# A change to a kernel

A Trainium2 kernel in raw Bass. Each change is traced through the code before it is run; then its result is given, and at the end why.

## The inputs

The reference program's inputs, by name, type and shape:

~~~text
L0_attn_hidden_states: float32 [8, 512, 128]
L0_attn_in_proj_w: float32 [512, 128]
L0_attn_conv_w: float32 [256, 1, 4]
L0_attn_conv_b: float32 [256]
L0_attn_x_proj_w: float32 [96, 256]
L0_attn_dt_proj_w: float32 [256, 64]
L0_attn_dt_proj_b: float32 [256]
L0_attn_dt_ln_w: float32 [64]
L0_attn_b_ln_w: float32 [16]
L0_attn_c_ln_w: float32 [16]
L0_attn_A_log: float32 [256, 16]
L0_attn_D: float32 [256]
L0_attn_out_proj_w: float32 [128, 256]
L0_ffn_gate_w: float32 [8, 128]
L0_ffn_gate_b: float32 [8]
L0_ffn_expert_bias: float32 [8]
L0_ffn_w1: float32 [8, 128, 512]
L0_ffn_b1: float32 [8, 512]
L0_ffn_w2: float32 [8, 512, 128]
L0_ffn_b2: float32 [8, 128]
L1_attn_Wq: float32 [128, 128]
L1_attn_bq: float32 [128]
L1_attn_Wk: float32 [128, 128]
L1_attn_bk: float32 [128]
L1_attn_Wv: float32 [128, 128]
L1_attn_bv: float32 [128]
L1_attn_Wo: float32 [128, 128]
L1_attn_bo: float32 [128]
L1_ffn_w_gate: int32 [384, 128]
L1_ffn_w_up: int32 [384, 128]
L1_ffn_w_down: int32 [128, 384]
~~~

## The kernel

This version passes the check below. Parts that the changes do not touch are left out, as marked.

~~~python
from contextlib import ExitStack
import numpy as np
import concourse.bass as bass
from concourse import mybir
F32 = mybir.dt.float32
BF16 = mybir.dt.bfloat16
I32 = mybir.dt.int32
U32 = mybir.dt.uint32
ALU = mybir.AluOpType
ACT = mybir.ActivationFunctionType
AX_X = mybir.AxisListType.X
P = 128
B, L, H = 8, 512, 128
NT = L // P
I, N, R, KC = 256, 16, 64, 4
NH = I // P
E, FF = 8, 512
FC = FF // P
HEADS, HD = 16, 8
WIN = 32
GQ = 32
G = L // GQ
KW = GQ + 2 * WIN
RG = 4
HID = 384
HC = HID // P
LN_EPS = 1e-5
RMS_EPS = 1e-6
NEG = -1e30
XW = R + 2 * N
TT = B * NT
MG = 4
NM = -(-(TT + E - 1) // MG) * MG
PACK = {}
_at = 0
for _name, _width in (("in_proj", 2 * I), ("x_proj", NH * XW), ("out_proj", NH * H), ("dt_proj", I),
                      ("wq", H), ("wk", H), ("wv", H), ("wo", H), ("conv_w", NH * KC), ("conv_b", NH),
                      ("dt_b", NH), ("a_log", NH * N), ("d", NH), ("gate_w", E), ("bq", 1), ("bk", 1),
                      ("bv", 1), ("bo_row", H), ("ln_row", XW), ("gate_b", E),
                      ("expert_b", E), ("ident", P), ("band", 3 * KW), ("heads", RG),
                      ("expert_no", E), ("rms_n", 3), ("below", P), ("tile_at", NM)):
    PACK[_name] = (_at, _at + _width)
    _at += _width
PACK_W = _at
ROUTE_SLOTS, ROUTE_TILES = 22, 25
RING = 4
MOE_BANKS = 3
WX_RING = 5
WX_B1, WX_W2, WX_B2 = FF, FF + FC, FF + FC + FC * H
WX = WX_B2 + H
CONSTS, FFN_CONSTS = 19, 21
DVE_C = 4
MOE_AT = 4
SLOTS = 28
ATTN_AT = 10
FFN_AT = {12: 0, 16: 1, 20: 2}
PRE_AT = {0: ["xnT"], 1: ["hs0"], 2: ["hs1"], 3: ["zg0"], 4: ["conv1", "sg0"], 5: ["conv2", "zg1"], 6: ["conv3", "sg1"], 8: ["th1"], 9: ["xdbl"], 10: ["ss"], 12: ["xdr"], 13: ["bc"], 15: ["dtT"], 18: ["dtp0"], 19: ["drl0", "dtp1"], 21: ["drl1"], 22: ["de"], 23: ["dw"], 24: ["dln"], 25: ["dt"], 26: ["dtu"], 27: ["start"], 7: ["th0"]}
LAYER1_AT = {0: ["out"], 1: ["x1"], 2: ["ln_a"], 3: ["ln_b"], 4: ["q", "k"], 5: ["v0", "v1"], 6: ["v2", "v3"], 27: ["rden"]}
FINISH_AT = {0: ["rdT"], 5: ["avg"], 6: ["attnT"], 7: ["fin"], 8: ["y_out"]}
EDGE = [("attn", "y_end"), ("finish", "rdT"), ("pre", "xnT"), ("attn", "gated"), ("attn", "out")]
LAG = {"pre": -1, "scan": 0, "attn": 1, "late": 2, "finish": 2}
def plan():
    def of(kind, slot):
        for lane, at in (("late", slot + SLOTS), ("attn", slot)):
            for g in range(G):
                begin = ATTN_AT + 1 * g // 1
                if at == begin + {"scores": 0, "exp": 1, "values": 2}[kind] and (kind != "values" or g % 2):
                    yield lane, g
    slots = []
    for slot in range(SLOTS):
        units = []
        n = -(-4 * slot // 7)
        n = n if 7 * n // 4 == slot and n < N else None
        if slot == 0:
            units += [(lane, name, 0) for lane, name in EDGE]
        units += [(lane, "exp", g) for lane, g in of("exp", slot)]
        units += [(lane, "values", g) for lane, g in of("values", slot)]
        units += [(lane, "scores", g) for lane, g in of("scores", slot)]
        if n is not None and (slot or ("scan", "step") not in EDGE):
            units.append(("scan", "step", n))
        units += [(lane, "averages", g) for lane, g in of("values", slot)]
        if n is not None:
            units.append(("scan", "sum", n))
        units += [(lane, "rowmax", g) for lane, g in of("scores", slot)]
        units += [(lane, "turn", g) for lane, g in of("exp", slot)]
        for lane, at in (("finish", FINISH_AT), ("attn", LAYER1_AT), ("pre", PRE_AT)):
            for name in at.get(slot, []):
                if (lane, name) not in EDGE:
                    units.append((lane, name, 0))
        if slot == 10:
            units.append(("scan", "rows", 0))
        if slot in FFN_AT:
            units.append(("attn", "ffn", FFN_AT[slot]))
        if n is not None:
            units.append(("scan", "spread", n))
        slots.append(units)
    return slots
PLAN_AT = plan()
PLAN = [unit for units in PLAN_AT for unit in units]
LEAD = [("stats", 0), ("stats", 1), ("norm", 0), ("stats", 2), ("norm", 1)]
def early():
    at = {}
    def put(turn, slot, *units):
        at.setdefault((turn, slot), []).extend(units)
    for k in range(B):
        if k + 3 < B:
# ... lines 107 to 110 left out
        if k > 0:
            put(-1, k, ("gate", k - 1))
    put(-1, B, ("gate", B - 1))
    put(-1, B + 1, ("pick", 0))
    put(-1, B + 2, ("count", 0))
# ... lines 116 to 118 left out
    for m in range(NM + 2):
        slot = MOE_AT + m * (SLOTS - MOE_AT) // (NM + 2)
        if m >= 2:
            put(0, slot, ("add", m - 2))
        if m + 1 < NM:
            put(0, slot, ("xt", m + 1))
        if m < NM:
            put(0, slot, ("up", m))
        if 1 <= m <= NM:
            put(0, slot, ("down", m - 1))
    put(1, 0, ("clear", 0), ("rows", 0))
    return at
EARLY_AT = early()
L0_USES = [n for lane, n, k in PLAN if lane == "pre" and n in ("xnT", "hs0", "hs1", "zg0", "zg1", "th0", "th1",
                                                                "xdbl", "dtT", "dtp0", "dtp1")]
L1_TURN = []
for _lane, _n, _k in PLAN:
    if _lane in ("attn", "late", "finish"):
        _keys = {"scores": [f"s{_k}"], "turn": [f"pT{_k}"], "values": [f"o{_k // 2}"],
                 "ffn": [f"gate{_k}", f"up{_k}"], "ln_b": ["xnT"]}.get(
                     _n, [_n] if _n in ("out", "q", "k", "v0", "v1", "v2", "v3", "rdT", "fin") else [])
        L1_TURN += [(LAG[_lane], _key) for _key in _keys]
L1_BANK = {"out": 0, "xnT": 1, "q": 0, "k": 1, "v0": 2, "v1": 0, "v2": 1, "v3": 2, "rdT": 2, "fin": 0,
           **{f"s{k}": k % 2 for k in range(G)}, **{f"pT{k}": k % 2 for k in range(G)},
           **{f"o{k}": 2 for k in range(G // 2)}, **{f"gate{k}": 2 for k in range(HC)},
           **{f"up{k}": (1, 1, 1)[k] for k in range(HC)}}
L1_AT = {_key: (_lag, _i) for _i, (_lag, _key) in enumerate(L1_TURN)}
L0_N = len(L0_USES)
assert L0_N == 11 and len(L1_AT) == len(L1_TURN) == 56
def l1_before(b, key, bank=None):
    lag, at = L1_AT[key]
    uses = [(q, i) for i, (q, other) in enumerate(L1_TURN) if bank is None or L1_BANK[other] == bank]
    if isinstance(b, int):
        return sum(0 <= turn - q < B and (turn < b + lag or i < at) for turn in range(1, b + lag + 1) for q, i in uses)
    first, second = sum(q == 1 for q, i in uses), sum(q == 2 for q, i in uses)
    return b * (first + second) + (first + second) * lag - first - 2 * second + sum(i < at for q, i in uses)
def program(nc, hidden, pack, wx_d, ffn_d, xn_d, xs_d, ys_d, bc_d, rd_d, out):
    ctx = ExitStack()
    with ctx:
        def sb(name, shape, dt=F32):
            return ctx.enter_context(nc.sbuf_tensor(name, shape, dt))
        def bank(name):
            return ctx.enter_context(nc.psum_tensor(name, [P, 512], F32))
        def sem(name):
            return ctx.enter_context(nc.semaphore(name))
        pk = sb("pk", [P, PACK_W])
        def pc(name, rows=P):
            a, z = PACK[name]
            return pk[0:rows, a:z]
        ffn = sb("ffn", [P, 3, HID])
        identb = sb("identb", [P, P], BF16)
        bandb = sb("bandb", [P, 3, RG, KW], BF16)
        belowb = sb("belowb", [P, P], BF16)
        onesb = sb("onesb", [P, P], BF16)
# ... lines 173 to 242 left out
        qbd = sb("qbd", [P, G, RG, GQ])
        kT = sb("kT", [P, RG, L + 2 * WIN])
        vw_all = sb("vw", [P, G, RG, HD * 4])
        vw = vw_all[0:KW]
        nmax = sb("nmax", [P, G, RG])
        pexp = [sb(f"pexp{k}", [P, RG, KW]) for k in range(2)]
        pT_all = sb("pT", [P, 4, RG * P])
        pT = [pT_all[0:KW, k, :] for k in range(4)]
# ... lines 251 to 253 left out
        o_all = sb("o_all", [P, 4, G, GQ])
# ... lines 255 to 281 left out
        work1 = bank("work1_l1")
        dBu = ctx.enter_context(nc.psum_tensor("dBu", [P, NH, L], F32))
# ... lines 284 to 298 left out
        s_free0 = sem("bank0_free")
        s_full1 = sem("work_l1_full")
        s_free1 = [sem(f"bank1_{k}_free") for k in range(3)]
        s_xa = [sem(f"xa{k}_in") for k in range(4)]
# ... lines 303 to 325 left out
        s_bc3 = sem("bc_steps")
        s_dab = sem("dt_abs_ready")
        s_de = sem("dt_exp_ready")
        s_dw = sem("dt_w_ready")
        s_dc = sem("dt_c_ready")
        s_dln = sem("dt_ln_ready")
        s_dt = sem("dt_ready")
        s_dtu = sem("dtu_ready")
        s_bcd = sem("bc_rows_stored")
        s_bcr = [sem(f"bc_ring{k}_in") for k in range(RING)]
        s_dA, s_dBu, s_h, s_hc = sem("dA_ready"), sem("dBu_ready"), sem("h_ready"), sem("hc_ready")
        s_ys = sem("y_summed")
        s_yg = sem("yg_ready")
        s_bias = sem("bias_steps")
        s_stat1, s_rstd1, s_xn1 = sem("stats1_ready"), sem("rstd1_ready"), sem("xn1_ready")
        s_nmax, s_rden, s_fth = sem("nmax_ready"), sem("rden_ready"), sem("ffn_tanh_ready")
        s_own, s_rdst, s_rdin = sem("own_head_rows_in"), sem("rden_stored"), sem("rden_rows_in")
        s_avg, s_attnT = sem("averages_ready"), sem("attnT_ready")
        block = ctx.enter_context(nc.Block())
        def seq(dram, b):
            if isinstance(b, int):
                return dram[b, :, :].rearrange("(j p) d -> p j d", p=P)
            return dram[bass.ds(b, 1), :, :].rearrange("o (j p) d -> p (o j) d", p=P)
        def tiles(dram, i):
            if isinstance(i, int):
                return dram[i, :, :, :].rearrange("j p d -> p j d")
            return dram[bass.ds(i, 1), :, :, :].rearrange("o j p d -> p (o j) d")
        def full0(eng, b, key):
            eng.wait_ge(s_full0, b * L0_N + L0_USES.index(key) + 1)
        def take0(eng, b, key):
            before(eng, s_free0, b * L0_N + L0_USES.index(key))
        def done0(eng, b, key):
            eng.wait_ge(s_free0, b * L0_N + L0_USES.index(key) + 1)
        def w1k(key):
            return bank1[L1_BANK[key]]
        def free1(key):
            return s_free1[L1_BANK[key]]
        def full1(eng, b, key):
            eng.wait_ge(s_full1, l1_before(b, key) + 1)
        def take1(eng, b, key):
            before(eng, free1(key), l1_before(b, key, L1_BANK[key]))
        def done1(eng, b, key):
            if not isinstance(b, int) or b >= 0:
                eng.wait_ge(free1(key), l1_before(b, key, L1_BANK[key]) + 1)
        def take1_after(eng, b, key, *read):
            take1(eng, b, key)
            for k in range(3):
                last = max([L1_AT[r] + (r,) for r in read if L1_BANK[r] == k != L1_BANK[key]], default=None)
                if last:
                    done1(eng, b, last[2])
        def before(eng, s, n):
            if isinstance(n, int) and n <= 0:
                return
            eng.wait_ge(s, n)
        def iterations(eng, body):
            for it in range(-1, B + 2):
                body(it, it % 2)
        def units(it):
            for slot in range(SLOTS):
                for lane, name, k in PLAN_AT[slot]:
                    b = it - LAG[lane]
                    if name == "rows" and isinstance(b, int) and b == 0:
                        b = B
                    if not isinstance(b, int) or 0 <= b < B:
                        yield name, k, b, LAG[lane] % 2
                if isinstance(it, int):
                    for name, k in EARLY_AT.get((it, slot), []):
                        yield name, k, 0, 0
        @block.sync
        def _(sp):
            def x_load(k):
                sp.dma_start(xa[k % 4], seq(hidden, k)).then_inc(s_xa[k % 4], 16)
# ... lines 398 to 403 left out
            def weights(m):
                e = sp.value_load(tile_e[0:1, m:m + 1], min_val=0, max_val=E - 1)
                sp.dma_start(wx[m % WX_RING], wx_d[:, bass.ds(e, 1), :].rearrange("p o c -> p (o c)")).then_inc(
                    s_wx[m % WX_RING], 16)
            def early(name, k):
# ... lines 409 to 428 left out
                elif name == "xt":
                    r = k // MG
                    if k % MG == MG - 1 and r + 2 < NM // MG:
                        sp.wait_ge(s_xgT, k + 1)
                        sp.dma_start(xg[r % 2], tiles(xs_d, r + 2)).then_inc(s_xg[r % 2], 16)
                elif name == "add":
                    r = k // MG
                    if k + WX_RING < NM or k % MG == MG - 1:
                        sp.wait_ge(s_myc, k + 1)
                    if k + WX_RING < NM:
# ... lines 439 to 441 left out
            def bc_rows(b, n):
                before(sp, s_hc, b * N + n - RING + 1)
                rows = bc_d[b:b + 1].rearrange("o (k n) t -> o n k t", k=2)
                sp.dma_start(bcr[n % RING][:], rows[:, n, :, :].to_broadcast([P, 2, L])).then_inc(s_bcr[n % RING], 16)
            def body(it, par):
                for name, k, b, odd in units(it):
                    early(name, k)
                    if name == "dtT":
                        done0(sp, b, "dtT")
                        sp.dma_start(bc_d[b], dtT[R:XW, :]).then_inc(s_bcd, 16)
                    if name == "start":
                        sp.wait_ge(s_bcd, b * 16 + 16)
                        for n in range(RING - 1):
                            bc_rows(b, n)
                    if name == "spread" and k + RING - 1 < N:
                        bc_rows(b, k + RING - 1)
                    if name == "xnT" and (not isinstance(b, int) or b + 1 < B):
                        full0(sp, b, "xnT")
                        sp.wait_ge(s_xast[b + 1], 16)
                        sp.dma_start(x_in[:], seq(xn_d, b + 1)).then_inc(s_xin, 16)
                    if name == "rdT":
                        done1(sp, b, f"gate{HC - 1}")
                        done1(sp, b, f"o{G // 2 - 1}")
                        for r in range(RG):
                            for h in range(4):
                                q = slice(32 * r + HD * h, 32 * r + HD * h + HD)
                                sp.dma_start(o_own[q, :], o_all[q, h, :, :].rearrange("p g q -> p (g q)")).then_inc(s_own, 16)
                        done1(sp, b, "rdT")
                        for r in range(RG):
                            rows = rd_d[b, r] if isinstance(b, int) else rd_d[bass.ds(b, 1), r].rearrange("o h g q -> (o h) g q")
                            sp.dma_start(rows.rearrange("h g q -> g h q"), rdenT[r * G:(r + 1) * G, :, :]).then_inc(s_rdst, 16)
                        sp.wait_ge(s_rdst, b * 64 + 64)
                        before(sp, s_out, b * 16)
                        rows = rd_d[b:b + 1] if isinstance(b, int) else rd_d[bass.ds(b, 1)]
                        sp.dma_start(rd_rows, rows.rearrange("o r h g q -> (o r h) (g q)").unsqueeze(1).to_broadcast(
                            [RG * 4, HD, L])).then_inc(s_rdin, 16)
                    if name == "y_out":
                        done1(sp, b, "fin")
                        sp.dma_start(seq(out, b), y_out[:]).then_inc(s_out, 16)
                    if name == "rows":
                        done1(sp, b - 1, "out")
                        sp.dma_start(x_res[:], seq(hidden, b)).then_inc(s_xres, 16)
            for name, k in LEAD:
# ... lines 485 to 489 left out
        def _(dve):
# ... lines 491 to 500 left out
            def stats_of(k):
                dve.wait_ge(s_xa[k % 4], k // 4 * 16 + 16)
                s = k % 2 * NT
                for j in range(NT):
                    v.bn_stats(stats[:, s + j, :], xa[k % 4][:, j, :]).then_inc(s_astat, 1)
                dve.wait_ge(s_astat, k * 9 + 4)
                before(dve, s_arstd, k - 1)
                v.memset(tick[:], 0.0)
                for j in range(NT):
                    v.bn_aggr(mv[:, s + j, :], stats[:, s + j, :]).then_inc(s_astat, 1)
                dve.wait_ge(s_astat, k * 9 + 8)
                v.tensor_scalar(var_e[:, s:s + NT], mv[:, s:s + NT, 1], LN_EPS, None, ALU.add).then_inc(s_astat, 1)
            def norm_of(k):
                dve.wait_ge(s_arstd, k + 1)
                s = k % 2 * NT
                for j in range(NT):
                    v.tensor_scalar(xna[k][:, j, :], xa[k % 4][:, j, :], mv[:, s + j, 0:1], rstd[:, s + j:s + j + 1],
                                    ALU.subtract, ALU.mult).then_inc(s_axn, 1)
# ... lines 519 to 524 left out
            v.tensor_scalar(pk[:, a + I:a + 2 * I], pk[:, a + I:a + 2 * I], 0.5, None, ALU.mult).then_inc(s_const, 1)
            v.tensor_copy(identb[:], pc("ident")).then_inc(s_const, 1)
            v.tensor_copy(bandb[:], pc("band").rearrange("p (v k) -> p v k", v=3).unsqueeze(2)
                          .to_broadcast([P, 3, RG, KW])).then_inc(s_const, 1)
            v.tensor_copy(belowb[:], pc("below")).then_inc(s_const, 1)
            for h in range(NH):
                v.tensor_scalar(diag_d[:, h, :], pc("ident"), pc("d")[:, h:h + 1], None, ALU.mult).then_inc(s_const, 1)
            v.tensor_tensor(gate_row[:], pc("gate_b"), pc("expert_b"), ALU.add).then_inc(s_const, 1)
            v.tensor_scalar(q_scale[:], pc("heads"), float(HD) ** -0.5, None, ALU.mult).then_inc(s_const, 1)
# ... lines 534 to 542 left out
            def routed(ins):
                route_no[0] += 1
                ins.then_inc(s_route, 1)
                dve.wait_ge(s_route, route_no[0])
            def pick():
                dve.wait_ge(s_agate, B)
                dve.wait_ge(s_zero, 16)
                routed(v.tensor_tensor(logits, gates_bank, gate_row[:].unsqueeze(1).to_broadcast([P, TT, E]), ALU.add))
                routed(v.tensor_reduce(lmax[:], logits, AX_X, ALU.max))
                routed(v.tensor_tensor(leq, logits, lmax[:].unsqueeze(2).to_broadcast([P, TT, E]), ALU.is_equal))
                routed(v.scalar_tensor_tensor(lcand, leq, -100.0, pc("expert_no").unsqueeze(1).to_broadcast([P, TT, E]),
                                              ALU.mult, ALU.add))
                routed(v.tensor_reduce(lmax[:], lcand, AX_X, ALU.min))
                routed(v.tensor_tensor(onehot[:], lcand, lmax[:].unsqueeze(2).to_broadcast([P, TT, E]), ALU.is_equal))
# ... lines 557 to 581 left out
            def early(name, k):
# ... lines 583 to 597 left out
                elif name == "clear":
                    v.memset(kT[:], 0.0).then_inc(s_clear, 1)
                    v.memset(bias_rows[:], 0.0).then_inc(s_bias, 1)
                    v.tensor_scalar(bias_rest[:], pc("bo_row"), 1.0, None, ALU.mult).then_inc(s_bias, 1)
# ... lines 602 to 609 left out
            def times_b(n, b, par):
                if n == 0:
                    dve.wait_ge(s_dtu, b + 1)
                dve.wait_ge(s_bcr[n % RING], (b * (N // RING) + n // RING) * 16 + 16)
                before(dve, s_h, b * N + n)
                v.tensor_tensor(dBu[:], dtu[par], bcr[n % RING][:, 0:1, :].to_broadcast([P, NH, L]),
                                ALU.mult).then_inc(s_dBu, 1)
# ... lines 617 to 637 left out
            def conv(k, b):
                tap = (1, 0, 2, 3)[k]
                for h in range(NH):
                    if k == 1:
                        dve.wait_ge(s_tap, b * NH + h + 1)
                        done0(dve, b, f"hs{h}")
                    else:
                        dve.wait_ge(s_conv, b * NH * (KC - 1) + (k - 2) * NH + h + 1)
                    v.scalar_tensor_tensor(z[k % 2][:, h, :], hs[:, h, tap:tap + L],
                                           half_c[:, h * KC + tap:h * KC + tap + 1], z[(k - 1) % 2][:, h, :],
                                           ALU.mult, ALU.add).then_inc(s_conv, 1)
            def pre(name, b, par):
# ... lines 650 to 672 left out
                elif name == "xdr":
# ... lines 674 to 676 left out
                    for k, (a, w) in enumerate(((0, R), (R, N), (R + N, N))):
                        last = v.tensor_tensor(xdr[:, :, a:a + w], xd[:, :, a:a + w],
                                               rr[:, :, k:k + 1].to_broadcast([P, NT, w]), ALU.mult)
                        last.then_inc(s_free0 if k == 2 else s_xdr, 1)
                elif name in ("drl0", "drl1"):
                    h = int(name[3:])
# ... lines 683 to 705 left out
            def layer1(name, k, b, par):
                if name == "gated":
                    dve.wait_ge(s_ys, b * (N + 1) + N + 1)
                    for h in range(NH):
                        v.tensor_tensor(dtu[par][:, h, :], y_bank[h][:], sg[par][:, h, :], ALU.mult).then_inc(s_yg, 1)
                elif name == "x1":
                    full1(dve, b, "out")
                    dve.wait_ge(s_moe, b * 16 * NT + 16 * NT)
                    v.tensor_tensor(x1r[par][:], x_res[:], w1k("out")[:].rearrange("p (j d) -> p j d", d=H),
                                    ALU.add).then_inc(free1("out"), 1)
                elif name == "ln_a":
                    done1(dve, b, "out")
                    before(dve, s_xn1, b * NT)
                    for j in range(NT):
                        v.bn_stats(stats1[:, j, :], x1r[par][:, j, :]).then_inc(s_stat1, 1)
                    dve.wait_ge(s_stat1, b * 10 + 4)
                    v.memset(tick[:], 0.0)
                    for j in range(NT):
                        v.bn_aggr(mv1[:, j, :], stats1[:, j, :]).then_inc(s_stat1, 1)
                    dve.wait_ge(s_stat1, b * 10 + 8)
                    v.tensor_scalar(var1[:], mv1[:, :, 1], LN_EPS, None, ALU.add).then_inc(s_stat1, 1)
                    v.tensor_scalar(shift1[:], mv1[:, :, 0], -1.0, None, ALU.mult).then_inc(s_stat1, 1)
                elif name == "rowmax":
                    full1(dve, b, f"s{k}")
                    v.tensor_reduce(nmax[:, k, :], w1k(f"s{k}")[:, 0:RG * KW].rearrange("p (r k) -> p r k", r=RG),
                                    AX_X, ALU.max, negate=True).then_inc(s_nmax, 1)
                elif name == "rden":
                    done1(dve, b, f"s{G - 1}")
                    if not isinstance(b, int) or b >= 1:
                        full1(dve, b - 1, "rdT")
                    v.reciprocal(rden[:], den[:]).then_inc(s_rden, 1)
                elif name == "ffn":
                    dve.wait_ge(s_fth, b * HC + k + 1)
                    v.scalar_tensor_tensor(fsg[:], fth[:], 1.0, w1k(f"gate{k}")[:], ALU.add,
                                           ALU.mult).then_inc(free1(f"gate{k}"), 1)
                    full1(dve, b, f"up{k}")
                    done1(dve, b, f"gate{k}")
                    v.tensor_tensor(fh[:, k, :], fsg[:], w1k(f"up{k}")[:], ALU.mult).then_inc(free1(f"up{k}"), 1)
                elif name == "y_out":
                    before(dve, s_out, b * 16)
                    full1(dve, b, "fin")
                    v.tensor_tensor(y_out[:], x1r[par][:], w1k("fin")[:].rearrange("p (j d) -> p j d", d=H),
                                    ALU.add).then_inc(free1("fin"), 1)
            def body(it, par):
                for name, k, b, odd in units(it):
# ... lines 751 to 764 left out
        def _(act):
# ... lines 766 to 787 left out
            def decays(n, b, par):
                if n == 0:
                    act.wait_ge(s_dt, b + 1)
                before(act, s_h, b * N + n - 1)
                for h in range(NH):
                    s.activation(dA[n % 2][:, h, 1:L], dt[par][:, h, 1:L], ACT.Exp,
                                 scale=neg_a[:, h, n:n + 1]).then_inc(s_dA, 1)
            def pre(name, b, par):
                if name == "xnT":
                    full0(act, b, name)
                    s.copy(xnT[:], bank0[:]).then_inc(s_free0, 1)
                elif name in ("hs0", "hs1"):
                    h = int(name[2:])
                    full0(act, b, name)
                    before(act, s_conv, b * NH * (KC - 1))
                    s.activation(z[0][:, h, :], bank0[:], ACT.Identity, bias=half_c[:, NH * KC + h:NH * KC + h + 1],
                                 scale=half_c[:, h * KC + 1:h * KC + 2]).then_inc(s_tap, 1)
                    s.copy(hs[:, h, 1:1 + L], bank0[:]).then_inc(s_free0, 1)
                elif name in ("zg0", "zg1"):
                    h = int(name[2:])
# ... lines 808 to 820 left out
                elif name == "dtT":
                    full0(act, b, name)
                    before(act, s_bcd, b * 16)
                    s.copy(dtT[:], bank0[0:XW, :]).then_inc(s_free0, 1)
                elif name in ("dtp0", "dtp1"):
                    h = int(name[3:])
# ... lines 827 to 837 left out
            def layer1(name, k, b, par):
                if name == "ln_b":
                    act.wait_ge(s_rstd1, b * 2 + 2)
                    for j in range(NT):
                        s.activation(xn1[:, j, :], x1r[par][:, j, :], ACT.Identity, bias=shift1[:, j:j + 1],
                                     scale=rstd1[:, j:j + 1]).then_inc(s_xn1, 1)
                    full1(act, b, "xnT")
                    s.copy(xn1T[:, WIN:WIN + L], w1k("xnT")[:]).then_inc(free1("xnT"), 1)
                elif name == "q":
                    full1(act, b, name)
                    q = w1k(name)[:].rearrange("p (g q) -> p g q", q=GQ)
                    for r in range(RG):
                        last = s.activation(qbd[:, :, r, :], q, ACT.Identity, bias=q_bias[:, r:r + 1],
                                            scale=q_scale[:, r:r + 1])
                    last.then_inc(free1(name), 1)
                elif name == "k":
                    full1(act, b, name)
                    if isinstance(b, int) and b == 0:
                        act.wait_ge(s_clear, 1)
                    for r in range(RG):
                        q = slice(32 * r, 32 * r + 32)
                        last = s.activation(kT[q, r, WIN:WIN + L], w1k(name)[q, :], ACT.Identity, bias=pc("bk")[q, :])
                    last.then_inc(free1(name), 1)
                elif name in ("v0", "v1", "v2", "v3"):
                    j = int(name[1:])
                    full1(act, b, name)
                    s.copy(vw[:, 4 * j:4 * j + 4, :, :],
                           w1k(name)[0:KW, :].rearrange("p (g r d) -> p g r d", g=4, r=RG)).then_inc(free1(name), 1)
                elif name == "exp":
                    act.wait_ge(s_nmax, b * G + k + 1)
                    if k >= 2:
                        full1(act, b, f"pT{k - 2}")
                    elif not isinstance(b, int) or b >= 1:
                        full1(act, b - 1, f"pT{G - 2 + k}")
                    if k == 0:
                        before(act, s_rden, b)
                    for r in range(RG):
                        last = s.activation(pexp[k % 2][:, r, :], w1k(f"s{k}")[:, r * KW:(r + 1) * KW], ACT.Exp,
                                            bias=nmax[:, k, r:r + 1], accum_out=den[:, r, k:k + 1])
                    last.then_inc(free1(f"s{k}"), 1)
                elif name == "turn":
                    full1(act, b, f"pT{k}")
                    s.copy(pT[k % 4][:], w1k(f"pT{k}")[0:KW, :]).then_inc(free1(f"pT{k}"), 1)
                elif name == "ffn":
                    full1(act, b, f"gate{k}")
                    s.activation(fth[:], w1k(f"gate{k}")[:], ACT.Tanh).then_inc(s_fth, 1)
                    if k == HC - 1:
                        s.preload_act_table_set("natural_log_exp_and_others")
                elif name == "averages":
                    key = f"o{k // 2}"
                    full1(act, b, key)
                    if k == 1:
                        before(act, s_own, b * 256)
                    s.copy(o_all[:, :, k - 1:k + 1, :].rearrange("p h g q -> p g h q"),
                           w1k(key)[:, 0:2 * P].rearrange("p (g h q) -> p g h q", g=2, h=4)).then_inc(free1(key), 1)
                elif name == "rdT":
                    full1(act, b, name)
                    before(act, s_rdst, b * 64)
                    s.copy(rdenT[:].rearrange("p h q -> p (h q)"), w1k(name)[0:RG * G, 0:P]).then_inc(free1(name), 1)
                elif name == "attnT":
                    act.wait_ge(s_avg, b + 1)
                    done1(act, b, f"up{HC - 1}")
                    s.activation(attnT[:], fth[:], ACT.Identity, bias=pc("bv")).then_inc(s_attnT, 1)
            def body(it, par):
                for name, k, b, odd in units(it):
                    if isinstance(it, int):
                        early(name, k)
                    if name == "step":
                        if k + 1 < N:
                            decays(k + 1, b, par)
                    else:
                        pre(name, b, 1 - par)
                        layer1(name, k, b, (par + odd) % 2)
            iterations(act, body)
        @block.gpsimd
        def _(pool):
            g_ = nc.gpsimd
            g_.memset(rbuf[:], 0.0).then_inc(s_constp, 1)
            def zero_slots():
                pool.wait_ge(s_constp, 1)
                pool.dma_start(xs_d.rearrange("i j p d -> (i j p d)").rearrange("(q r n) -> q r n", q=P, n=L),
                               rbuf[:, 0:1, :].to_broadcast([P, NM * H // L, L])).then_inc(s_zero, 16)
# ... lines 920 to 938 left out
            def rows(b):
                if isinstance(b, int) and b == 0:
                    for k in range(2):
                        pool.wait_ge(s_yst[k], 16 * NM // MG // 2)
                pool.wait_ge(s_xres, b * 16 + 16)
                pool.wait_ge(s_slot, b + 1)
                g_.tensor_tensor(tick_p[:], one[:], one[:], ALU.mult)
                for j in range(NT):
                    g_.indirect_dma_start(x_res[:, j, :], None, ys_d.rearrange("i j p d -> (i j p) d"),
                                          bass.IndirectOffsetOnAxis(ap=slot_b[:, j:j + 1], axis=0),
                                          compute_op=ALU.add).then_inc(s_moe, 16)
            def bc(b):
                done0(pool, b, "xdbl")
                if not isinstance(b, int) or b >= 1:
                    full0(pool, b - 1, "dtT")
                g_.tensor_tensor(xdn[:], xdr[:], pc("ln_row").unsqueeze(1).to_broadcast([P, NT, XW]),
                                 ALU.mult).then_inc(s_bc3, 1)
            def times_c(b, n):
                pool.wait_ge(s_dBu, b * N + n + 2)
                pool.wait_ge(s_bcr[n % RING], (b * (N // RING) + n // RING) * 16 + 16)
                before(pool, s_ys, b * (N + 1) + n)
                g_.tensor_tensor(hc[n % 2][:], hst[n % 2][:], bcr[n % RING][:, 1:2, :].to_broadcast([P, NH, L]),
                                 ALU.mult).then_inc(s_hc, 1)
            def body(it, par):
                for name, k, b, odd in units(it):
# ... lines 964 to 969 left out
                    elif name == "avg":
                        pool.wait_ge(s_own, b * 256 + 256)
                        pool.wait_ge(s_rdin, b * 16 + 16)
                        g_.tensor_tensor(fth[:], fth[:], rd_rows, ALU.mult).then_inc(s_avg, 1)
# ... lines 974 to 987 left out
        def _(pe):
# ... lines 989 to 992 left out
            def early(name, k):
# ... lines 994 to 1006 left out
                elif name == "count":
                    pe.wait_ge(s_route, 6)
                    oh = onehot[:].rearrange("p t e -> p (t e)")
                    t.matmul(rank2d, belowb[:], oh, start=True, stop=True)
                    t.matmul(tot_bank, onesb[:], oh, start=True, stop=True).then_inc(s_count, 1)
                elif name == "xt":
                    r, j = divmod(k, MG)
                    pe.wait_ge(s_xg[r % 2], 16 * (r // 2) + 16)
                    before(pe, s_myc, k - MOE_BANKS + 1)
                    t.transpose(moe_bank[k % MOE_BANKS][:, 0:P], xg[r % 2][:, j, :], ident).then_inc(s_xgT, 1)
                elif name == "up":
                    pe.wait_ge(s_xgTc, k + 1)
# ... lines 1019 to 1032 left out
            def sum_y(b, n):
                if n == 0:
                    if isinstance(b, int) and b == 0:
                        pe.wait_ge(s_route, ROUTE_SLOTS)
                    before(pe, s_yg, NH * b)
                    for h in range(NH):
                        last = t.matmul(y_bank[h][:], diag_d[:, h, :], u[:, h, :], start=True, stop=False)
                    last.then_inc(s_ys, 1)
                pe.wait_ge(s_hc, b * N + n + 1)
                for h in range(NH):
                    last = t.matmul(y_bank[h][:], ident, hc[n % 2][:, h, :], start=False, stop=(n == N - 1))
                last.then_inc(s_ys, 1)
            def pre(name, b, par):
                if name == "xnT":
                    take0(pe, b, name)
                    pe.wait_ge(s_xin, b * 16 + 16)
                    for j in range(NT):
                        last = t.transpose(bank0[:, j * P:(j + 1) * P], x_in[:, j, :], ident)
                    last.then_inc(s_full0, 1)
                elif name in ("hs0", "hs1", "zg0", "zg1"):
                    k = ("hs0", "hs1", "zg0", "zg1").index(name)
                    take0(pe, b, name)
                    t.matmul(bank0[:], pc("in_proj")[:, k * P:(k + 1) * P], xnT[:], start=True,
                             stop=True).then_inc(s_full0, 1)
                elif name == "xdbl":
                    take0(pe, b, name)
                    for j in range(NT):
                        for h in range(NH):
                            last = t.matmul(bank0[:, j * XW:(j + 1) * XW], u[:, h, j * P:(j + 1) * P],
                                            pc("x_proj")[:, h * XW:(h + 1) * XW], start=(h == 0), stop=(h == NH - 1))
                    last.then_inc(s_full0, 1)
                elif name == "dtT":
                    take0(pe, b, name)
                    pe.wait_ge(s_bc3, b + 1)
                    for j in range(NT):
                        last = t.transpose(bank0[0:XW, j * P:(j + 1) * P], xdn[:, j, :], ident)
                    last.then_inc(s_full0, 1)
                elif name in ("dtp0", "dtp1"):
                    h = int(name[3:])
                    take0(pe, b, name)
                    t.matmul(bank0[:], pc("dt_proj", R)[:, h * P:(h + 1) * P], dtT[0:R, :], start=True,
                             stop=True).then_inc(s_full0, 1)
            def layer1(name, k, b, par):
                if name == "y_end":
                    sum_y(b, N - 1)
                elif name == "out":
                    take1(pe, b, name)
                    if isinstance(b, int) and b == 0:
                        pe.wait_ge(s_myc, NM)
                    pe.wait_ge(s_yg, NH * b + NH)
                    for j in range(NT):
                        q = slice(j * P, (j + 1) * P)
                        for h in range(NH):
                            last = t.matmul(w1k(name)[:, q], dtu[par][:, h, q], pc("out_proj")[:, h * P:(h + 1) * P],
                                            start=(h == 0), stop=(h == NH - 1))
                    last.then_inc(s_full1, 1)
                elif name == "ln_b":
                    take1(pe, b, "xnT")
                    for j in range(NT):
                        pe.wait_ge(s_xn1, b * NT + j + 1)
                        last = t.transpose(w1k("xnT")[:, j * P:(j + 1) * P], xn1[:, j, :], ident)
                    last.then_inc(s_full1, 1)
                elif name in ("q", "k"):
                    take1_after(pe, b, name, "xnT")
                    t.matmul(w1k(name)[:], pc("w" + name), xn1T[:, WIN:WIN + L], start=True,
                             stop=True).then_inc(s_full1, 1)
                elif name in ("v0", "v1", "v2", "v3"):
                    j = int(name[1:])
                    take1(pe, b, name)
                    for g in range(4):
                        a = (4 * j + g) * GQ
                        last = t.matmul(w1k(name)[0:KW, g * P:(g + 1) * P], xn1T[:, a:a + KW], pc("wv"),
                                        start=True, stop=True)
                    last.then_inc(s_full1, 1)
                elif name == "scores":
                    key = f"s{k}"
                    if k == 0:
                        done1(pe, b, "q")
                        done1(pe, b, "k")
                    take1(pe, b, key)
                    v = 0 if k == 0 else (2 if k == G - 1 else 1)
                    t.matmul(w1k(key)[:, 0:RG * KW], identb[:], bandb[:, v, :, :].rearrange("p r k -> p (r k)"),
                             start=True, stop=False)
                    t.matmul(w1k(key)[:, 0:RG * KW], qbd[:, k, :, :].rearrange("p h q -> p (h q)"),
                             kT[:, :, k * GQ:k * GQ + KW], start=False, stop=True).then_inc(s_full1, 1)
                elif name == "turn":
                    key = f"pT{k}"
                    take1_after(pe, b, key, f"s{k}")
                    for r in range(RG):
                        last = t.transpose(w1k(key)[0:KW, r * P:(r + 1) * P], pexp[k % 2][:, r, :], ident)
                    last.then_inc(s_full1, 1)
                elif name == "values":
                    key = f"o{k // 2}"
                    take1_after(pe, b, key, f"v{k // 4}", f"pT{k - 1}", f"pT{k}")
                    for c in range(2):
                        for r in range(RG):
                            last = t.matmul(w1k(key)[32 * r:32 * r + 32, c * P:(c + 1) * P], vw[:, k - 1 + c, r, :],
                                            pT[(k - 1 + c) % 4][:, r * P:(r + 1) * P], start=True, stop=True)
                    last.then_inc(s_full1, 1)
                elif name == "ffn":
                    for j, key in enumerate((f"gate{k}", f"up{k}")):
                        take1(pe, b, key)
                        t.matmul(w1k(key)[:], ffn[:, j, k * P:(k + 1) * P], xn1T[:, WIN:WIN + L], start=True,
                                 stop=True).then_inc(s_full1, 1)
                elif name == "rdT":
                    take1_after(pe, b, name, f"o{G // 2 - 1}")
                    pe.wait_ge(s_rden, b + 1)
                    t.transpose(w1k(name)[0:RG * G, 0:P], rden[:].rearrange("p r g -> p (r g)"), ident).then_inc(s_full1, 1)
                elif name == "fin":
                    take1_after(pe, b, name, *[f"up{c}" for c in range(HC)])
                    if isinstance(b, int) and b == 0:
                        pe.wait_ge(s_bias, 9)
                    t.matmul(w1k(name)[:].rearrange("p (j d) -> p j d", d=H), onesb[0:96, :],
                             bias_rows[:].unsqueeze(1).to_broadcast([96, NT, H]), start=True, stop=False)
                    for j in range(NT):
                        q = slice(j * P, (j + 1) * P)
                        for c in range(HC):
                            t.matmul(w1k(name)[:, q], fh[:, c, q], ffn[:, 2, c * P:(c + 1) * P], start=False, stop=False)
                    pe.wait_ge(s_attnT, b + 1)
                    for j in range(NT):
                        q = slice(j * P, (j + 1) * P)
                        last = t.matmul(w1k(name)[:, q], attnT[:, q], pc("wo"), start=False, stop=(j == NT - 1))
                    last.then_inc(s_full1, 1)
            def body(it, par):
                for name, k, b, odd in units(it):
                    if isinstance(it, int):
                        early(name, k)
                    if name == "sum":
                        if k:
                            sum_y(b, k - 1)
                    else:
                        pre(name, b, 1 - par)
                        layer1(name, k, b, (par + odd) % 2)
            iterations(pe, body)
def kernel(**inputs):
# ... lines 1168 to 1171 left out
    def cols(m):
        return np.concatenate([m[i:i + P].reshape(P, -1) for i in range(0, m.shape[0], P)], axis=1)
    def rows(m):
        return np.concatenate([m, np.zeros((P - m.shape[0], m.shape[1]), m.dtype)], axis=0)
    def spread(m):
        return np.broadcast_to(m.reshape(1, -1), (P, m.size))
    q, k = np.arange(P)[:, None] % GQ, np.arange(KW)[None, :]
    inside = (k >= q) & (k <= q + 2 * WIN)
    band = [np.where(m, 0.0, NEG).astype(f) for m in (inside & (k >= WIN), inside, inside & (k < WIN + GQ))]
    ln_row = np.concatenate([a["L0_attn_dt_ln_w"], a["L0_attn_b_ln_w"], a["L0_attn_c_ln_w"]])
    parts = {
# ... lines 1183 to 1209 left out
    args = [nc.dram_tensor(n, m.shape, mybir.dt.from_np(m.dtype), kind="ExternalInput").ap() for n, m in arrays.items()]
    out = nc.dram_tensor("out", (B, L, H), F32, kind="ExternalOutput").ap()
    xn_d = nc.dram_tensor("xn_d", (B, L, H), F32, kind="Internal").ap()
    xs_d = nc.dram_tensor("xs_d", (NM // MG, MG, P, H), F32, kind="Internal").ap()
    ys_d = nc.dram_tensor("ys_d", (NM // MG, MG, P, H), F32, kind="Internal").ap()
    bc_d = nc.dram_tensor("bc_d", (B, 2 * N, L), F32, kind="Internal").ap()
    rd_d = nc.dram_tensor("rd_d", (B, RG, 4, G, GQ), F32, kind="Internal").ap()
# ... lines 1217 to 1220 left out
~~~

## The check

Each version is built for the chip and then run in the instruction-level simulator with its race detector on. The run must end, and the outputs must be finite and agree with the reference within bounds. A version can fail by a data race, a semaphore race, a deadlock, NaN or inf, wrong values, a read of memory that it has not written, or a refusal by the build. The simulator fills memory that was never written with NaN and refuses most reads of bytes that still belong to an earlier tile.

## Change 1, to the kernel above

~~~diff
--- before.py
+++ after.py
@@ -57,6 +57,7 @@
 PRE_AT = {0: ["xnT"], 1: ["hs0"], 2: ["hs1"], 3: ["zg0"], 4: ["conv1", "sg0"], 5: ["conv2", "zg1"], 6: ["conv3", "sg1"], 8: ["th1"], 9: ["xdbl"], 10: ["ss"], 12: ["xdr"], 13: ["bc"], 15: ["dtT"], 18: ["dtp0"], 19: ["drl0", "dtp1"], 21: ["drl1"], 22: ["de"], 23: ["dw"], 24: ["dln"], 25: ["dt"], 26: ["dtu"], 27: ["start"], 7: ["th0"]}
 LAYER1_AT = {0: ["out"], 1: ["x1"], 2: ["ln_a"], 3: ["ln_b"], 4: ["q", "k"], 5: ["v0", "v1"], 6: ["v2", "v3"], 27: ["rden"]}
 FINISH_AT = {0: ["rdT"], 5: ["avg"], 6: ["attnT"], 7: ["fin"], 8: ["y_out"]}
+PT_AT = (3, 0, 1, 2)
 EDGE = [("attn", "y_end"), ("finish", "rdT"), ("pre", "xnT"), ("attn", "gated"), ("attn", "out")]
 LAG = {"pre": -1, "scan": 0, "attn": 1, "late": 2, "finish": 2}
 def plan():
@@ -338,7 +339,7 @@
         s_yg = sem("yg_ready")
         s_bias = sem("bias_steps")
         s_stat1, s_rstd1, s_xn1 = sem("stats1_ready"), sem("rstd1_ready"), sem("xn1_ready")
-        s_nmax, s_rden, s_fth = sem("nmax_ready"), sem("rden_ready"), sem("ffn_tanh_ready")
+        s_pexp, s_nmax, s_rden, s_fth = sem("pexp_part_ready"), sem("nmax_ready"), sem("rden_ready"), sem("ffn_tanh_ready")
         s_own, s_rdst, s_rdin = sem("own_head_rows_in"), sem("rden_stored"), sem("rden_rows_in")
         s_avg, s_attnT = sem("averages_ready"), sem("attnT_ready")
         block = ctx.enter_context(nc.Block())
@@ -874,7 +875,7 @@
                     for r in range(RG):
                         last = s.activation(pexp[k % 2][:, r, :], w1k(f"s{k}")[:, r * KW:(r + 1) * KW], ACT.Exp,
                                             bias=nmax[:, k, r:r + 1], accum_out=den[:, r, k:k + 1])
-                    last.then_inc(free1(f"s{k}"), 1)
+                        last.then_inc(s_pexp if r < RG - 1 else free1(f"s{k}"), 1)
                 elif name == "turn":
                     full1(act, b, f"pT{k}")
                     s.copy(pT[k % 4][:], w1k(f"pT{k}")[0:KW, :]).then_inc(free1(f"pT{k}"), 1)
@@ -1117,9 +1118,13 @@
                              kT[:, :, k * GQ:k * GQ + KW], start=False, stop=True).then_inc(s_full1, 1)
                 elif name == "turn":
                     key = f"pT{k}"
-                    take1_after(pe, b, key, f"s{k}")
                     for r in range(RG):
-                        last = t.transpose(w1k(key)[0:KW, r * P:(r + 1) * P], pexp[k % 2][:, r, :], ident)
+                        if r < RG - 1:
+                            pe.wait_ge(s_pexp, (b * G + k) * (RG - 1) + r + 1)
+                        else:
+                            take1(pe, b, key)
+                        a = PT_AT[r] * P
+                        last = t.transpose(w1k(key)[0:KW, a:a + P], pexp[k % 2][:, r, :], ident)
                     last.then_inc(s_full1, 1)
                 elif name == "values":
                     key = f"o{k // 2}"
@@ -1127,7 +1132,7 @@
                     for c in range(2):
                         for r in range(RG):
                             last = t.matmul(w1k(key)[32 * r:32 * r + 32, c * P:(c + 1) * P], vw[:, k - 1 + c, r, :],
-                                            pT[(k - 1 + c) % 4][:, r * P:(r + 1) * P], start=True, stop=True)
+                                            pT[(k - 1 + c) % 4][:, PT_AT[r] * P:(PT_AT[r] + 1) * P], start=True, stop=True)
                     last.then_inc(s_full1, 1)
                 elif name == "ffn":
                     for j, key in enumerate((f"gate{k}", f"up{k}")):
~~~

### Trace

1. Hunks in order.
 - `PT_AT = (3, 0, 1, 2)`: new constant tuple, column blocks of a `pT` bank.
 - New semaphore `s_pexp`.
 - ACT `exp`: each of the four `activation` calls now increments. r = 0, 1, 2 go to `s_pexp`, r = 3 goes to `free1(f"s{k}")`.
 - PE `turn`: `take1_after(...)` is removed from the top. r = 0..2 wait on `s_pexp`, r = 3 does `take1`. The destination column becomes `PT_AT[r] * P`.
 - PE `values`: the moving operand reads block `PT_AT[r]` of `pT`.

2. Names and counts of `s_pexp`. Per (b, k) ACT adds RG - 1 = 3. The wait is `(b * G + k) * (RG - 1) + r + 1`.
 - With b = 0, k = 0, the waits are 1, 2, 3.
 - With b = 0, k = 7, ACT has added 21 before this unit, so the waits are 22, 23, 24.
 - With b = 7, k = 15, the base is 127 * 3 = 381 and the waits are 382, 383, 384, which equals 8 * 16 * 3.
 - Only ACT increments it, in unit order, and nothing in the printed code clears it.

 The ScalarE queue is strict FIFO, so value r + 1 names activation r. The counts agree.

3. Does `free1(f"s{k}")` still count one per unit? Only r = 3 takes the `else` arm of `s_pexp if r < RG - 1 else free1(...)`. The totals used by `l1_before` and by `done1(dve, b, f"s{G - 1}")` are unchanged.

4. Does the column move stay consistent to the reader? `turn` writes `a:a + P` with `a = PT_AT[r] * P`: r = 0 at 384:512, r = 1 at 0:128, r = 2 at 128:256, r = 3 at 256:384. ACT copies the whole `w1k(f"pT{k}")[0:KW, :]`, 512 columns, to `pT[k % 4]`. `values` reads `PT_AT[r] * P:(PT_AT[r] + 1) * P`, so head group r meets its own probabilities. All four blocks are written before `s_full1` rises on the last transpose. Values are right if the order of accesses holds.

5. Was the removed `take1_after` holding anything besides the same bank? `L1_BANK` gives `s{k}` = k % 2 and `pT{k}` = k % 2. In `take1_after`, the test `L1_BANK[r] == k != L1_BANK[key]` never selects `s{k}`, so the old call was only `take1`. That `take1` waited until the bank's previous use was freed.

 Which use is that? Scores k sit at slot 10 + k, turn k at slot 11 + k.
 - In slot 12 the order is exp 1, scores 2 (bank 0), turn 1 (bank 1), then ffn 0, whose `up0` is in bank 1. So `up0` comes after `pT1`.
 - Slots 16 and 20 repeat this with turns 5 and 9.
 - At k = 15, slot 26 holds turn 15 and nothing else of bank 1 after scores 15.

 The previous use of the bank is therefore `s{k}` itself. The old code let no transpose start before all four activations had read the bank.

6. Does the new code overwrite score bytes still to be read? Scores fill `0:RG * KW` = 0:384, part r at 96r:96r + 96.
 - Transpose 0 writes 384:512, outside the scores.
 - Transpose 1 runs at part count 2, when 0:192 is spent, and writes 0:128.
 - Transpose 2 runs at part count 3, when 0:288 is spent, and writes 128:256.
 - Transpose 3 writes 256:384 after `take1`, when all is spent.

 The DVE `rowmax` read finished before the exps through `act.wait_ge(s_nmax, b * G + k + 1)`. By bytes, no overwrite occurs.

7. By banks the question differs: may PE write the bank while ACT reads it? Take b = 0, k = 0, bank 0 of `bank1`.
 - ACT issues activation r = 0 (columns 0:96), then r = 1 (96:192), r = 2 and r = 3 with no wait between them.
 - PE, at `pe.wait_ge(s_pexp, 1)`, is released by the end of activation 0 and writes 384:512 of partitions 0:96.
 - Activation 1 reads 96:192 of all 128 partitions of the same 2 KiB bank. Nothing orders it with transpose 0: ACT waits for no PE step inside the loop, and PE waits only for part 0.
 - Transpose 1 has the same relation to activation 2, and transpose 2 to activation 3.

 Quadrants 0, 1 and 2 are shared.

 The Trainium skill's PSUM page says that a TensorE write and a ScalarE access to one bank and one 32-partition quadrant at the same time raise `PSUM_COLLISION`, disjoint columns included. It also says colliding readers mostly get wrong data, and that guarding must be by bank and quadrant, not by address. The column rotation separates addresses only. This is an unordered pair of the bank-conflict kind.

8. Could timing keep them apart? Activations 1 to 3 are queued directly behind activation 0. Each reads 96 columns with a `[128,1]` bias, and the skill's ScalarE page puts an ACTIVATE's fixed cost in the hundreds of nanoseconds. PE is released as soon as part 0 finishes, while three activations remain. Overlap is the purpose of the change and is to be expected for most k, provided PE has reached the unit. Even where PE arrives late, no semaphore states the order.

9. Written bits: a transpose beginning an accumulation clears bits over the bank, not data. The skill's PSUM page states that the unwritten bytes stay readable by ScalarE. Scores of parts 1 to 3 have already been summed by both matmuls, since `full1` of `s{k}` preceded `rowmax`. Clearing bits therefore harms no open group, and this closes.

10. `pexp` slots: transpose r reads `pexp[k % 2][:, r, :]` after its own part. Reuse at exp k + 2 waits for `full1(act, b, f"pT{k}")`, which rises on the last transpose. For k = 0 and 1 of a later b it waits on `pT{G - 2 + k}` of b - 1. This is held.

11. Deadlock: PE in `turn` k waits on exps k, which wait on `rowmax` k and on `pT{k - 2}`, all earlier in PE's order. No cycle arises. Operands of `transpose` and `matmul` keep their shapes, and one added semaphore is a small growth; the total is in partly omitted lines.

12. Weighing: data layout, counts, buffer reuse and progress all close. The remaining fault is the early transposes writing the very bank whose later score parts ACT is still reading, unordered from the first unit b = 0, k = 0 onward. The race check should meet it before any value comparison. The doubt is whether bank granularity or byte granularity is applied to this pair. The forecast is a race through a PSUM bank conflict.

Verdict before the run: it fails with a data race (chance of passing: 23 in 100).

### Result

The version failed with a data race.

~~~text
PsumBankConflict: PSUM bank conflict (core 0): PE WRITE(work1) and the earlier Activation READ(work1) both use PSUM bank 1, partitions 0-31, and nothing orders them: the earlier instruction is Activation instruction #318 and engine PE is only synchronized with Activation instructions through #315.
Prior Instruction I-4197 : ACT Activation out=[dt.float32@pexp0_set+288:[[384, 128], [1, 96]], dt.float32@den_set+48:[[64, 128], [1, 1]]] in=[dt.float32@work1_set+288:[[512, 128], [1, 96]], dt.float32@nmax_set+3:[[64, 128], [1, 1]], 1, 0] func=ActivationFunctionType.Exp  update:S[bank1_0_free]++1
Current Instruction I-7849 :  PE Matmult wait:S[pexp_part_ready]>=1 out=[dt.float32@work1_set+384:[[512, 96], [1, 128]]] in=[dt.float32@pk_set+2025:[[2624, 128], [1, 128]], dt.float32@pexp0_set:[[384, 128], [1, 96]]] start_tensor_calc=True stop_tensor_calc=True is_transpose=True tile_size=(128, 128) tile_position=(0, 0) 
~~~

## Trying a fix

Step 7 found it. The PE write of `work1` columns 384:512 is transpose r = 0 after `s_pexp >= 1`. The earlier Activation read at column 288, with `update:S[bank1_0_free]++1`, is part r = 3. PE is synchronized only through #315, while #318 is unordered. A repair must give `pT{k}` another bank than `s{k}`: bank `(k + 1) % 2` holds live scores, bank 2 does not.

~~~diff
--- before.py
+++ after.py
@@ -141,5 +141,5 @@
         L1_TURN += [(LAG[_lane], _key) for _key in _keys]
 L1_BANK = {"out": 0, "xnT": 1, "q": 0, "k": 1, "v0": 2, "v1": 0, "v2": 1, "v3": 2, "rdT": 2, "fin": 0,
-           **{f"s{k}": k % 2 for k in range(G)}, **{f"pT{k}": k % 2 for k in range(G)},
+           **{f"s{k}": k % 2 for k in range(G)}, **{f"pT{k}": 2 for k in range(G)},
            **{f"o{k}": 2 for k in range(G // 2)}, **{f"gate{k}": 2 for k in range(HC)},
            **{f"up{k}": (1, 1, 1)[k] for k in range(HC)}}
@@ -1119,9 +1119,10 @@
                 elif name == "turn":
                     key = f"pT{k}"
+                    take1(pe, b, key)
                     for r in range(RG):
                         if r < RG - 1:
                             pe.wait_ge(s_pexp, (b * G + k) * (RG - 1) + r + 1)
                         else:
-                            take1(pe, b, key)
+                            done1(pe, b, f"s{k}")
                         a = PT_AT[r] * P
                         last = t.transpose(w1k(key)[0:KW, a:a + P], pexp[k % 2][:, r, :], ident)
~~~

Transposes now write bank 2 while the exps read bank 0 or 1. `take1` first waits for earlier bank 2 uses, and `done1` on `s{k}` guards part 3. `l1_before` recounts every bank from the map. `values` k follows `turn` k in bank 2, so its own `take1` covers both copies. In PE order every needed release belongs to an earlier unit, so no cycle appears. The remaining risk is an ordering in left-out lines that leaned on the old banks. Chance of passing: 88 in 100.

The patched version passed the check.

The run confirms that with every `pT{k}` in bank 2 the check finds no conflict; the patched version was not run on a chip. The patch cures the fault and keeps the waits per part. For even k from 2 on they let no transpose start early: `take1` there also waits for `averages` k - 1 to free bank 2, and ACT runs that unit after `exp` k. Transposes can still precede the later parts at k = 0 and at odd k. It gives up the alternation of `pT` banks. `PT_AT` is no longer needed. "bank `(k + 1) % 2` holds live scores" is false at k = 15, which has no `s16`. "A repair must give `pT{k}` another bank" is too strong: waiting with `take1` before all four transposes, as the old code did, also orders the accesses, but it gives up the early transposes.

## Why change 1 failed

The deciding rule, from the Trainium skill's PSUM page, goes by bank and 32-partition quadrant, so `PT_AT` separates only columns.

Before the change, `take1_after` stood before all four transposes and waited on `free1`, which within an `exp` unit only the last activation raised.

A chip would be harmed where the two accesses overlap: the page reports `PSUM_COLLISION` and mostly wrong data for the colliding reader. The failing version itself was not run on a chip.

The trace in hindsight. Step 7 decided it. It took transpose 0 against activation 1 as its example; the message reports transpose 0 against activation 3 of the same unit, which follows from the same missing wait.

Step 11 has one slip: "wait on `rowmax` k and on `pT{k - 2}`, all earlier in PE's order". `rowmax` runs on DVE; what stands earlier on PE is scores k, which `rowmax` waits for.

Step 8's expectation of overlap is a guess about timing. Step 11's remark on the semaphore total rests on left-out lines. The result settles step 12's doubt: the check goes by bank and partitions, not bytes.

The trace named no second fault, and the patched version's pass shows none that the first had hidden.

To carry over. When a wait for a whole PSUM bank is split into waits per part, check whether another engine may still read or write any column of that bank in the same 32-partition quadrants. Moving the writes to spent columns does not order the two engines.
